# A change to a kernel

A Trainium2 kernel in raw Bass. Each change is traced through the code before it is run; then its result is given, and at the end why.

## The inputs

The reference program's inputs, by name, type and shape:

~~~text
x: float32 [16, 128, 256]
ctx_1024: float32 [16, 128, 256]
mask_SxS2_fk0: float32 [128, 128]
mask_BxS2_bf0: bool [16, 128]
L0_attn_W_in: float32 [256, 512]
L0_attn_conv_w: float32 [256, 1, 3]
L0_attn_W_B: float32 [256, 16]
L0_attn_W_C: float32 [256, 16]
L0_attn_W_delta: float32 [256, 256]
L0_attn_delta_base: float32 [256]
L0_attn_W_tau: float32 [256, 256]
L0_attn_A_log: float32 [256, 16]
L0_attn_W_out: float32 [256, 256]
L0_xattn_Wq: float32 [256, 256]
L0_xattn_bq: float32 [256]
L0_xattn_Wk: float32 [256, 256]
L0_xattn_bk: float32 [256]
L0_xattn_Wv: float32 [256, 256]
L0_xattn_bv: float32 [256]
L0_xattn_Wo: float32 [256, 256]
L0_xattn_bo: float32 [256]
L0_ffn_gate_w: float32 [256, 4]
L0_ffn_gate_b: float32 [4]
L0_ffn_sw1: float32 [2, 256, 1024]
L0_ffn_sb1: float32 [2, 1024]
L0_ffn_sw2: float32 [2, 1024, 256]
L0_ffn_sb2: float32 [2, 256]
L0_ffn_rw1: float32 [4, 256, 1024]
L0_ffn_rb1: float32 [4, 1024]
L0_ffn_rw2: float32 [4, 1024, 256]
L0_ffn_rb2: float32 [4, 256]
L1_attn_Wq: float32 [256, 512]
L1_attn_Wkv: float32 [256, 1024]
L1_attn_Wo: float32 [512, 256]
L1_xattn_W_q: float32 [256, 256]
L1_xattn_b_q: float32 [256]
L1_xattn_W_k: float32 [256, 256]
L1_xattn_b_k: float32 [256]
L1_xattn_W_v: float32 [256, 256]
L1_xattn_b_v: float32 [256]
L1_xattn_W_o: float32 [256, 256]
L1_xattn_b_o: float32 [256]
L1_ffn_Wr: float32 [8, 256]
L1_ffn_br: float32 [8]
L1_ffn_W1: float32 [8, 1024, 256]
L1_ffn_b1: float32 [8, 1024]
L1_ffn_W2: float32 [8, 256, 1024]
L1_ffn_b2: float32 [8, 256]
L1_ffn_gamma: float32 [256]
L1_ffn_beta: float32 [256]
~~~

## The kernel

This version passes the check below. Parts that the changes do not touch are left out, as marked.

~~~python
from contextlib import ExitStack
import numpy as np
import concourse.bass as bass
from concourse import mybir
ALU = mybir.AluOpType
ACT = mybir.ActivationFunctionType
AX = mybir.AxisListType
# ... lines 8 to 13 stand in the diff
KT = DM // P
GB = 4
GROUPS = TILES // GB
GT = GB * SEQ
LN_EPS = 1e-5
class Chain:
    def __init__(self, engine, sem):
        self.engine, self.sem = engine, sem
        self.done, self.base, self.inside = 0, 0, None
    def link(self, instruction):
        instruction.then_inc(self.sem, 1)
        self.done += 1
        self.engine.wait_ge(self.sem, self.base + self.done)
    def enter(self, turn, links):
        self.before, self.links = self.done, links
        self.base, self.done = turn * links + self.before, 0
    def leave(self, turns):
        assert self.done == self.links, (self.done, self.links)
        self.base, self.done = 0, self.before + turns * self.links
class Core:
    def __init__(self, nc, ctx):
        self.nc, self.ctx = nc, ctx
    def sem(self, name):
        return self.ctx.enter_context(self.nc.semaphore(name))
    def stage_sems(self, prefix, names):
        return {n: self.nc.alloc_semaphore(prefix + n) for n in names.split()}
    def retire(self, sems):
        nc, handles = self.nc, list(sems.values())
        numbers = sorted(h.num for h in handles)
        with nc.Block() as block:
            @block.sync
            def _(sp):
                at = 0
                while at < len(numbers):
                    end = at
                    while end + 1 < len(numbers) and numbers[end + 1] == numbers[end] + 1:
                        end += 1
                    sp.sem_clear(range(numbers[at], numbers[end] + 1))
                    at = end + 1
        for h in handles:
            nc.release_semaphore(h)
    def keep(self, name, shape, dt=F32):
        return self.ctx.enter_context(self.nc.sbuf_tensor(name, shape, dt))
def product(nc, out, lhs, rhs, first, last, skip=False):
    (lh, ll), (rh, rl) = lhs, rhs
    nc.tensor.matmul(out, lh, rl, start=first, stop=False, skip_group_check=skip)
    nc.tensor.matmul(out, ll, rh, start=False, stop=False, skip_group_check=skip)
    return nc.tensor.matmul(out, lh, rh, start=False, stop=last, skip_group_check=skip)
def variance(core, dve, chain, variance_ready, tiles=slice(0, TILES)):
# ... lines 63 to 70 left out
    nc.vector.scalar_tensor_tensor(out=var, in0=diff, scalar=0.25, in1=var,
                                   op0=ALU.mult, op1=ALU.add).then_inc(variance_ready, 1)
def inverse_deviation(core, pool, variance_ready, scale_ready, parts=((0, GB), (GB, TILES)), count=1):
    pool.wait_ge(variance_ready, count)
    for start, end in parts:
        core.nc.gpsimd.tensor_tensor(core.ln[:, 3, start:end], core.ln[:, 1, start:end],
                                     core.minus_half[:, start:end], ALU.pow).then_inc(scale_ready, 1)
def split_low(core, dve, raw, split, w_high, w_low):
    for i, (whole, (high, low)) in enumerate(zip(raw, split)):
        dve.wait_ge(w_high, i + 1)
        core.nc.vector.tensor_tensor(low[:], whole, high[:].bitcast(F32), ALU.subtract).then_inc(w_low, 1)
# ... lines 82 to 87 stand in the diff
    ident_set = core.sem("ident_set")
    with nc.Block() as block:
        @block.sync
        def _(sp):
            sp.dma_start(core.x[:], w["x"]).then_inc(x_in, 16)
# ... lines 93 to 98 stand in the diff
                                    fill=1.0, base=0, pattern=[[-1, P]], channel_multiplier=1)
        @block.vector
        def _(dve):
            dve.wait_ge(x_in, 16)
            for t in range(TILES):
                nc.vector.bn_stats(st[:, t, :], core.x[:, t, :])
def state_space(core, w):
    nc, x, ident = core.nc, core.x, core.ident
    STATE = w["A_log"].shape[2]
    PAIRS = STATE // 2
    PAD = SEQ + 2
    EPS_DA = 1e-6
    LEAST_A = -1e16
    with ExitStack() as ctx:
        def sb(name, shape, dt=F32):
            return ctx.enter_context(nc.sbuf_tensor("m_" + name, shape, dt))
        def ps(name, shape):
            return ctx.enter_context(nc.psum_tensor("m_" + name, shape, F32))
# ... lines 117 to 121 left out
        raw = [w_in, w_bc, w_delta, w_tau, w_out]
# ... lines 123 to 132 left out
        xnt = (sb("xnt_hi", [P, KT, GT], F32R), sb("xnt_lo", [P, KT, GT], F32R))
# ... lines 134 to 139 left out
        gate = sb("gate", [P, KT, GT])
# ... lines 141 to 162 left out
        s = core.stage_sems("m_", names)
        FRONT = 3
        def run(engine, front, slot, close, chain=None, links=0):
# ... lines 166 to 487 left out
                def layer_norm(g):
                    for t in range(GB):
                        last = nc.vector.tensor_scalar(xn[:, t, :], x[:, bass.ds(g * GB + t, 1), :].squeeze(1),
                                                       core.ln[:, 0, bass.ds(g * GB + t, 1)],
                                                       core.ln[:, 3, bass.ds(g * GB + t, 1)],
                                                       ALU.subtract, ALU.mult)
                    last.then_inc(s["xn_ready"], 1)
# ... lines 495 to 514 left out
                dve.sem_inc(s["x_updated"], 1)
# ... lines 516 to 674 left out
def cross_attention(core, w, name, masked):
    nc, x, ident = core.nc, core.x, core.ident
    HEADS, HD = 16, DM // 16
# ... lines 678 to 681 left out
    SLOTS = BATCH * ROWS
    UB = 2
    UT, US, UNITS = UB * SEQ, UB * ROWS, BATCH // UB
    TURN, USE, SCALE, HEADS_TURN, PROJECT, ADD = 2, 3, 7, 8, 9, 11
    BODY = 2 * US
    HEAD = ADD
    LOOPS = (SLOTS - HEAD) // BODY
    with ExitStack() as ctx:
        def sb(n, shape, dt=F32):
            return ctx.enter_context(nc.sbuf_tensor(f"{name}_{n}", shape, dt))
        def ps(n):
            return ctx.enter_context(nc.psum_tensor(f"{name}_{n}", [P, GT], F32))
        raw = [sb(n, [P, KT, DM]) for n in ("w_q", "w_k", "w_v", "w_o")]
# ... lines 695 to 705 left out
            keep = sb("keep", [P, TILES, SEQ])
        xn = sb("xn", [P, UB, DM])
        xnt = (sb("xnt_hi", [P, KT, UT], F32R), sb("xnt_lo", [P, KT, UT], F32R))
# ... lines 709 to 718 left out
        mixed = sb("mixed", [P, DM])
# ... lines 720 to 727 left out
        s = core.stage_sems(name + "_", names)
        LOADS = 9 + 2 * masked
        taken = s["scores_taken"] if masked else s["shift_ready"]
        def run(engine, front, step, chain=None, links=0):
# ... lines 732 to 793 left out
                pe.sem_inc(s["out_ready"], 1)
# ... lines 795 to 962 left out
                dve.sem_inc(s["x_updated"], 1)
                def layer_norm(t):
                    for b in range(UB):
                        last = nc.vector.tensor_scalar(xn[:, b, :], x[:, bass.ds(t * UB + b, 1), :].squeeze(1),
                                                       core.ln[:, 0, bass.ds(t * UB + b, 1)],
                                                       core.ln[:, 3, bass.ds(t * UB + b, 1)],
                                                       ALU.subtract, ALU.mult)
                    last.then_inc(s["xn_ready"], 1)
# ... lines 971 to 1058 left out
                        nc.vector.tensor_tensor(xb, xb, ps_p[:, DM:2 * DM], ALU.add).then_inc(s["x_updated"], 1)
# ... lines 1060 to 1070 left out
def experts(core, w, name, shared, routed, softmax_first, out=None):
    nc, x, ident = core.nc, core.x, core.ident
    final = out is not None
    E, PAIRS = shared + routed, (shared + routed) // 2
    FF = w[f"{name}_W1"].shape[3]
    FT = FF // P
    STEPS = 2 * GROUPS * FT
    UP, HID, RING = 3, 3, 4
    LAG = 3
    TOP = 2
    with ExitStack() as ctx:
        def sb(n, shape, dt=F32):
            return ctx.enter_context(nc.sbuf_tensor(f"{name}_{n}", shape, dt))
        def ps(n):
            return ctx.enter_context(nc.psum_tensor(f"{name}_{n}", [P, GT], F32))
        w_r, w_r_hi, w_r_lo = (sb(f"w_r{i}", [P, KT, P], F32R if i else F32) for i in range(3))
        logits_t = sb("logits_t", [routed, TILES * SEQ])
        b_r, b_1, b_2 = sb("b_r", [P, routed]), sb("b_1", [P, E, FT]), sb("b_2", [P, E, DM])
        before = sb("before", [P, routed, routed])
        raw = sb("raw_1", [P, KT, FF]), sb("raw_2", [P, FT, DM])
        w_1 = [(sb(f"w1_hi{j}", [P, KT, FF], F32R), sb(f"w1_lo{j}", [P, KT, FF], F32R)) for j in range(2)]
        w_2 = [(sb(f"w2_hi{j}", [P, FT, DM], F32R), sb(f"w2_lo{j}", [P, FT, DM], F32R)) for j in range(2)]
        zero = sb("zero", [P, 1, 1])
        b_now = sb("b_now", [P, 2, FT])
        xnt = (sb("xnt_hi", [P, KT, TILES * SEQ], F32R), sb("xnt_lo", [P, KT, TILES * SEQ], F32R))
        y = sb("y", [P, TILES, DM]) if final else x
        normal = [y[:, g * GB:(g + 1) * GB, :] for g in range(GROUPS)] if final else \
            [sb(f"xn{g}", [P, GB, DM]) for g in range(2)] * 2
        hid = sb("hid", [P, HID, GT])
        hid_hi, hid_lo = sb("hid_hi", [P, RING, GT], F32R), sb("hid_lo", [P, RING, GT], F32R)
        gates = sb("gates", [P, TILES, E])
        score, excess = sb("score", [P, TILES, routed]), sb("excess", [P, TILES, routed])
        rank, best = sb("rank", [P, TILES, routed]), sb("best", [P, TILES])
        above, equal = (sb(n, [P, TILES, routed, routed]) for n in ("above", "equal"))
        if final:
            gamma, beta = sb("gamma", [P, DM]), sb("beta", [P, DM])
        ps_u = [ps(f"u{i}") for i in range(UP)]
        ps_a = [[ps(f"a{i}{j}") for j in range(2)] for i in range(2)]
        ps_r = ps("r")
        ps_x = [ps_u[0:2], ps_a[0]] * 2
# ... lines 1111 to 1113 left out
        s = core.stage_sems(name + "_", names)
        SMALL = 5 + 2 * final
        def group_of(step):
            return step // (GROUPS * FT), step // FT % GROUPS, step % FT
        with nc.Block() as block:
# ... lines 1119 to 1137 left out
                pool.sem_inc(s["w_split"], 2)
# ... lines 1139 to 1143 left out
                nc.gpsimd.tensor_copy(w_r_hi[:], w_r[:]).then_inc(s["router_ready"], 1)
# ... lines 1145 to 1169 left out
                pe.sem_inc(s["down_done"], RING + GROUPS * FT)
# ... lines 1171 to 1180 left out
                def route(g):
                    pe.wait_ge(s["xn_low"], KT * g + KT)
                    if g >= 2:
                        pe.wait_ge(s["logits_copied"], g - 1)
                    for k in range(KT):
                        last = product(nc, ps_a[1][g % 2][:], [a[:, k, :] for a in (w_r_hi, w_r_lo)],
                                       [a[:, k, g * GT:(g + 1) * GT] for a in xnt], k == 0, k == KT - 1)
                    last.then_inc(s["logits_turned"], 1)
                def turn_back(g):
                    pe.wait_ge(s["logits_copied"], g + 1)
                    for t in range(GB * g, GB * g + GB):
                        last = nc.tensor.transpose(ps_r[:, t * routed:(t + 1) * routed],
                                                   logits_t[:, t * P:(t + 1) * P], ident[0:routed, 0:routed])
                    return last
# ... lines 1195 to 1231 left out
                def copy_logits(g):
                    ac.wait_ge(s["logits_turned"], g + 1)
                    nc.scalar.activation(logits_t[:, g * GT:(g + 1) * GT], ps_a[1][g % 2][0:routed, :],
                                         ACT.Copy).then_inc(s["logits_copied"], 1)
# ... lines 1236 to 1246 left out
                ac.sem_inc(s["hid_ready"], UP)
                ac.sem_inc(s["hid_high"], HID)
# ... lines 1249 to 1267 left out
            def _(dve):
# ... lines 1269 to 1272 left out
                def layer_norm(g):
                    if not final and g >= 2:
                        dve.wait_ge(s["xn_turned"], KT * (g - 1))
                    for t in range(GB):
                        last = normalise(core, normal[g][:, t, :], GB * g + t)
                    last.then_inc(s["xn_ready"], 1)
# ... lines 1279 to 1318 left out
                dve.sem_inc(s["hid_low"], HID)
                dve.sem_inc(s["acc_taken"], 2)
                FIRST_ACC = FT - 1 + LAG + 1
                BIAS_LEAD = 4
                def two_experts(e2, finish):
                    for n in range(STEPS - FT + FIRST_ACC + 1):
                        if n < STEPS:
                            dve.wait_ge(s["hid_high"], HID + e2 * STEPS + n + 1)
                            nc.vector.tensor_tensor(hid_lo[:, n % RING, :], hid[:, n % HID, :],
                                                    hid_hi[:, n % RING, :].bitcast(F32),
                                                    ALU.subtract).then_inc(s["hid_low"], 1)
                        r, late = divmod(n + BIAS_LEAD - FIRST_ACC, FT)
# ... lines 1331 to 1338 left out
                        r, late = divmod(n - FIRST_ACC, FT)
                        if late == 0 and 0 <= r < STEPS // FT:
                            q = e2 * (STEPS // FT) + r
                            j, g, _ = group_of(r * FT)
                            dve.wait_ge(s["down_done"], RING + GROUPS * FT + FT * q + FT)
                            for t in range(GB):
                                yt = y[:, g * GB + t, :]
# ... lines 1346 to 1353 left out
                        r, late = divmod(n - 5 - FIRST_ACC, FT)
# ... lines 1355 to 1362 left out
                def normalise_result(g):
                    dve.wait_ge(s["scale2_ready"], g + 1)
                    dve.wait_ge(s["beta_added"], 1)
# ... lines 1366 to 1370 left out
                    for t in range(g * GB, (g + 1) * GB):
                        last = nc.vector.scalar_tensor_tensor(out=x[:, t, :], in0=y[:, t, :],
                                                              scalar=core.ln[:, 3, t:t + 1], in1=x[:, t, :],
                                                              op0=ALU.mult, op1=ALU.add)
                    last.then_inc(s["x_updated"], 1)
                with dve.Fori(0, PAIRS - 1) as e2:
                    chain.enter(e2, STEPS // FT)
                    two_experts(e2, False)
                    chain.leave(PAIRS - 1)
                two_experts(PAIRS - 1, True)
                if final:
# ... lines 1382 to 1387 stand in the diff
    INNER = HEADS * HD
    SIDES = P // HD
    JT = INNER // P
    VW = HD + 1
    SCALE = 16.0
    LEAST_NORM, LEAST_SUM = 1e-12, 1e-6
    RING = 4
    with ExitStack() as ctx:
        def sb(n, shape, dt=F32):
            return ctx.enter_context(nc.sbuf_tensor(f"a_{n}", shape, dt))
        def ps(n):
            return ctx.enter_context(nc.psum_tensor(f"a_ps_{n}", [P, GT], F32))
        raw = [sb("w_q", [P, KT, INNER]), sb("w_kv", [P, KT, 2 * INNER]), sb("w_o", [P, JT, DM])]
# ... lines 1401 to 1405 left out
        xnt = (sb("xnt_hi", [P, KT, SEQ], F32R), sb("xnt_lo", [P, KT, SEQ], F32R))
# ... lines 1407 to 1413 left out
        mixed = sb("mixed", [P, INNER])
# ... lines 1415 to 1417 left out
        ps_x = ps("x")
# ... lines 1419 to 1423 left out
        s = core.stage_sems("a_", names)
        FIRST, PEELED, LAST = -2, 1, TILES + 1
        LOOPS = (TILES - 4) // RING
        def turns(engine, step, chain=None, links=0):
# ... lines 1428 to 1431 left out
            with engine.Fori(0, LOOPS) as g:
                if chain:
                    chain.enter(g, RING * links)
                for i in range(RING):
                    step(g * RING + PEELED + i, (PEELED + i) % RING, lambda n: True)
                if chain:
                    chain.leave(LOOPS)
            for t in range(PEELED + LOOPS * RING, LAST):
                plain(t)
        with nc.Block() as block:
            @block.sync
# ... lines 1443 to 1448 stand in the diff
                nc.gpsimd.memset(less_scale[:], -SCALE)
                nc.gpsimd.memset(minus_half[:], -0.5).then_inc(s["consts_set"], 1)
                inverse_deviation(core, pool, s["variance_ready"], s["scale_ready"])
                pool.wait_ge(s["consts_set"], 1)
                def step(t, at, on):
# ... lines 1454 to 1464 left out
            def _(pe):
                pe.wait_ge(s["consts_set"], 1)
                def step(t, at, on):
# ... lines 1468 to 1488 left out
                    if on(2):
                        pe.wait_ge(s["xn_ready"], t + 3)
                        if on(-1):
                            pe.wait_ge(s["x_updated"], t)
# ... lines 1493 to 1495 left out
                        last.then_inc(s["xn_turned"], 1)
                    if on(0):
                        pe.wait_ge(s["qt_ready"], t + 1)
                        pe.wait_ge(s["kt_ready"], t + 1)
                        for o in range(SIDES):
                            part = slice(o * HD, (o + 1) * HD)
# ... lines 1502 to 1505 left out
                    if on(2):
                        pe.wait_ge(s["xn_low"], t + 3)
                    if on(-1):
# ... lines 1509 to 1513 left out
                        last.then_inc(s["out_ready"], 1)
# ... lines 1515 to 1565 left out
            def _(dve):
# ... lines 1567 to 1573 left out
                def layer_norm(j, at):
                    nc.vector.tensor_scalar(xn[:, at % RING, :], entry(x, j), core.ln[:, 0, bass.ds(j, 1)],
                                            core.ln[:, 3, bass.ds(j, 1)], ALU.subtract,
                                            ALU.mult).then_inc(s["xn_ready"], 1)
# ... lines 1578 to 1580 left out
                dve.sem_inc(s["x_updated"], 1)
                def step(t, at, on):
# ... lines 1583 to 1606 left out
                        nc.vector.tensor_tensor(xb, xb, ps_x[:, DM:2 * DM], ALU.add).then_inc(s["x_updated"], 1)
                        dve.wait_ge(s["x_updated"], t + 1)
                        nc.vector.bn_stats(entry(core.stats, t - 1), xb)
                    if on(1):
                        dve.wait_ge(s["norm_ready"], t + 2)
                        qk_at = qk[:, (at + 1) % RING].rearrange("p a (h d) -> p (a h) d", d=HD)
                        nc.vector.tensor_tensor(qk_at, qk_at, norm[:, (at + 1) % RING].unsqueeze(2)
                                                .to_broadcast([P, 2 * HEADS, HD]), ALU.mult).then_inc(s["unit_ready"], 1)
# ... lines 1615 to 1635 left out
def rows(a):
# ... lines 1637 to 1640 left out
    at = {f"{name}_W{c}": (f"{prefix}_W{underscore}{c}", turned) for c in "qkvo"}
# ... lines 1642 to 1647 left out
LAYOUT = {
# ... lines 1649 to 1674 left out
    "e1_W1": ("L1_ffn_W1", lambda a: stacked(a.swapaxes(1, 2))),
    "e1_b1": ("L1_ffn_b1", lambda a: a.reshape(len(a), -1, P).transpose(2, 0, 1)),
    "e1_W2": ("L1_ffn_W2", lambda a: stacked(a.swapaxes(1, 2))),
    "e1_b2": ("L1_ffn_b2", as_is),
    "e1_gamma": ("L1_ffn_gamma", as_is),
    "e1_beta": ("L1_ffn_beta", as_is),
# ... lines 1681 to 1686 stand in the diff
def decoder(nc, w, out):
    with ExitStack() as ctx:
        core = Core(nc, ctx)
        core.x = core.keep("x_stream", [P, TILES, DM])
        core.stats = core.keep("stats", [P, TILES, 6])
# ... lines 1692 to 1704 stand in the diff
    nc = bacc.Bacc("TRN2", target_bir_lowering=False, num_devices=1)
    arrays, w = {}, {}
    for name, (source, lay) in LAYOUT.items():
        sources = (source,) if isinstance(source, str) else source
        arrays[name] = lay(*(np.asarray(inputs[n]) for n in sources))
    arrays = {"in_" + n: np.ascontiguousarray(a) for n, a in (arrays | constants()).items()}
# ... lines 1711 to 1716 left out
~~~

## The check

Each version is built for the chip and then run in the instruction-level simulator with its race detector on. The run must end, and the outputs must be finite and agree with the reference within bounds. A version can fail by a data race, a semaphore race, a deadlock, NaN or inf, wrong values, a read of memory that it has not written, or a refusal by the build. The simulator fills memory that was never written with NaN and refuses most reads of bytes that still belong to an earlier tile.

## Change 1, to the kernel above

~~~diff
--- before.py
+++ after.py
@@ -8,6 +8,7 @@
 F32 = mybir.dt.float32
 F32R = mybir.dt.float32r
 U8 = mybir.dt.uint8
+U32 = mybir.dt.uint32
 P = 128
 BATCH, SEQ, DM = 16, 128, 256
 TILES = BATCH
@@ -82,6 +83,9 @@
 def normalise(core, out, tile):
     return core.nc.vector.tensor_scalar(out, core.x[:, tile, :], core.ln[:, 0, tile:tile + 1],
                                         core.ln[:, 3, tile:tile + 1], ALU.subtract, ALU.mult)
+def clear_blocks(core, sp):
+    rows = core.sorted_in.rearrange("(b p) d -> p b d", p=P)
+    sp.dma_start(rows, core.zeros[:].unsqueeze(1).to_broadcast([P, rows.shape[1], DM])).then_inc(core.blocks_cleared, 16)
 def load(core, w):
     nc = core.nc
     x_in, st = core.sem("x_in"), core.stats
@@ -93,6 +97,7 @@
         @block.gpsimd
         def _(pool):
             nc.gpsimd.memset(core.minus_half[:], -0.5)
+            nc.gpsimd.memset(core.zeros[:], 0.0)
             nc.gpsimd.memset(core.ident[:], 0.0).then_inc(ident_set, 1)
             pool.wait_ge(ident_set, 1)
             nc.gpsimd.affine_select(out=core.ident[:], in_=core.ident[:], compare_op=ALU.not_equal,
@@ -1382,6 +1387,448 @@
                     normalise_result(GROUPS - 2)
                     normalise_result(GROUPS - 1)
         core.retire(s)
+def routed_experts(core, w, name, out):
+    nc, x, ident = core.nc, core.x, core.ident
+    E, TOP = w[f"{name}_W1"].shape[0], 2
+    FF = w[f"{name}_W1"].shape[3]
+    FT = FF // P
+    BT, NB = core.block_rows, core.blocks
+    LEVELS = TILES * SEQ // BT
+    UP, HID, RING = 3, 3, 4
+    LAG = 3
+    BODY = 4
+    LOOPS, REST = divmod(NB, BODY)
+    FIRST_OUT = FT - 1 + LAG + 1
+    with ExitStack() as ctx:
+        def sb(n, shape, dt=F32):
+            return ctx.enter_context(nc.sbuf_tensor(f"{name}_{n}", shape, dt))
+        def ps(n):
+            return ctx.enter_context(nc.psum_tensor(f"{name}_{n}", [P, GT], F32))
+        routed = E
+        w_r, w_r_hi, w_r_lo = (sb(f"w_r{i}", [P, KT, P], F32R if i else F32) for i in range(3))
+        logits_t = sb("logits_t", [routed, TILES * SEQ])
+        b_r = sb("b_r", [P, routed])
+        before = sb("before", [P, routed, routed])
+        upper, ones = sb("upper", [P, P]), sb("ones", [P, P])
+        levels = sb("levels", [P, E, LEVELS])
+        numbers = sb("numbers", [P, NB, E])
+        gamma, beta = sb("gamma", [P, DM]), sb("beta", [P, DM])
+        b_1, b_2 = sb("b_1", [P, BODY, FT]), sb("b_2", [P, BODY, DM])
+        raw = sb("raw_1", [P, KT, FF]), sb("raw_2", [P, FT, DM])
+        fetched = [raw[0][:].rearrange("p k (t d) -> p (k t) d", d=DM), raw[1][:]]
+        w_1 = [(sb(f"w1_hi{j}", [P, KT, FF], F32R), sb(f"w1_lo{j}", [P, KT, FF], F32R)) for j in range(2)]
+        w_2 = [(sb(f"w2_hi{j}", [P, FT, DM], F32R), sb(f"w2_lo{j}", [P, FT, DM], F32R)) for j in range(2)]
+        xnt = [(sb(f"xnt_hi{j}", [P, KT, GT], F32R), sb(f"xnt_lo{j}", [P, KT, GT], F32R)) for j in range(2)]
+        y = sb("y", [P, TILES, DM])
+        normal = [y[:, g * GB:(g + 1) * GB, :] for g in range(GROUPS)]
+        block_in = sb("block_in", [P, 2, GB, DM])
+        block_out = sb("block_out", [P, 2, GB, DM])
+        hid = sb("hid", [P, HID, GT])
+        hid_hi, hid_lo = sb("hid_hi", [P, RING, GT], F32R), sb("hid_lo", [P, RING, GT], F32R)
+        score, excess, rank = (sb(n, [P, TILES, E]) for n in ("score", "excess", "rank"))
+        best = sb("best", [P, TILES])
+        above, equal = (hid[:, i:i + 2, :].rearrange("p a (t e f) -> p (a t) e f", e=E, f=E) for i in (0, 0))
+        chosen = sb("chosen", [P, TILES + 1, E])
+        choice = sb("choice", [P, TOP, TILES, E])
+        gates = sb("gates", [P, TILES, E])
+        gate = sb("gate", [P, TOP, TILES])
+        used, start, end = (sb(n, [P, E]) for n in ("used", "start", "end"))
+        place = sb("place", [P, TILES, E])
+        full = sb("full", [P, E, LEVELS])
+        earlier = sb("earlier", [P, E, E])
+        past = sb("past", [P, NB, E])
+        row_f, row = sb("row_f", [P, TOP, TILES]), sb("row", [P, TOP, TILES], U32)
+        owner_f, owner = sb("owner_f", [P, NB]), sb("owner", [P, NB], U32)
+        ps_u = [ps(f"u{i}") for i in range(UP)]
+        ps_a = [[ps(f"a{i}{j}") for j in range(2)] for i in range(2)]
+        ps_r = ps("r")
+        ps_x = [ps_u[0:2], ps_a[0]] * 2
+        counts = ps_u[2][:, 0:(TILES + 1) * E].rearrange("p (t e) -> p t e", e=E)
+        names = ("small_loaded w1_loaded w2_loaded w_high w_split router_ready variance_ready scale_ready xn_ready "
+                 "xn_turned xn_high xn_low columns_set logits_turned logits_copied logits_ready excess_ready exp_ready "
+                 "chosen_ready counts_ready table_ready sorted_ready block_loaded block_turned block_high block_low "
+                 "up_ready hid_ready hid_high hid_low down_done out_ready out_stored out_free fetched_ready mixed "
+                 "variance2_ready scale2_ready beta_added x_updated stored chain")
+        s = core.stage_sems(name + "_", names)
+        SMALL = 9
+        def rows_of(dram, n):
+            return dram.rearrange("(b p) d -> p b d", p=P)[:, bass.ds(n * GB, GB), :]
+        def run(engine, body, chain=None, links=0):
+            with engine.Fori(0, LOOPS) as k:
+                if chain:
+                    chain.enter(k, links)
+                body(k, BODY)
+                if chain:
+                    chain.leave(LOOPS)
+            body(LOOPS, REST)
+        def steps(k, size):
+            return [(i, k * (BODY * FT) + i) for i in range(size * FT + FIRST_OUT - FT + 1)]
+        def more(k, size, j):
+            return size == BODY or j + 1 < size
+        with nc.Block() as block:
+            @block.sync
+            def _(sp):
+                sp.dma_start(w_r[:, :, 0:routed], w[f"{name}_Wr"]).then_inc(s["small_loaded"], 16)
+                for t, n in ((before, "before"), (upper, "upper"), (levels, "levels"), (numbers, "numbers")):
+                    sp.dma_start(t[:], w[f"{name}_{n}"]).then_inc(s["small_loaded"], 16)
+                for t, n in ((b_r, "br"), (gamma, "gamma"), (beta, "beta")):
+                    sp.dma_start(t[:], w[f"{name}_{n}"].partition_broadcast(P)).then_inc(s["small_loaded"], 16)
+                sp.wait_ge(s["table_ready"], 1)
+                def body(k, size):
+                    for j in range(size):
+                        n = k * BODY + j
+                        e = sp.value_load(owner[0:1, bass.ds(n, 1)], min_val=0, max_val=E - 1)
+                        sp.wait_ge(s["w_split"], 4 * n + 2)
+                        sp.dma_start(raw[0][:], w[f"{name}_W1"][bass.ds(e, 1)].squeeze(0)).then_inc(s["w1_loaded"], 16)
+                        sp.dma_start(b_1[:, j, :], w[f"{name}_b1"][:, bass.ds(e, 1), :].squeeze(1)).then_inc(s["w1_loaded"], 16)
+                        sp.wait_ge(s["w_split"], 4 * n + 4)
+                        sp.dma_start(raw[1][:], w[f"{name}_W2"][bass.ds(e, 1)].squeeze(0)).then_inc(s["w2_loaded"], 16)
+                        sp.dma_start(b_2[:, j, :], w[f"{name}_b2"][bass.ds(e, 1)].squeeze(0).partition_broadcast(P)
+                                     ).then_inc(s["w2_loaded"], 16)
+                        sp.wait_ge(s["sorted_ready"], 16 * TOP * TILES)
+                        sp.wait_ge(s["block_turned"], KT * n + KT)
+                        sp.dma_start(block_in[:, j % 2], rows_of(core.sorted_in, n)).then_inc(s["block_loaded"], 16)
+                run(sp, body)
+                for g in range(GROUPS):
+                    sp.wait_ge(s["x_updated"], g + 1)
+                    sp.dma_start(out[:, g * GB:(g + 1) * GB, :],
+                                 x[:, g * GB:(g + 1) * GB, :]).then_inc(s["stored"], 16)
+                sp.wait_ge(s["stored"], 16 * GROUPS)
+            @block.gpsimd
+            def _(pool):
+                nc.gpsimd.memset(ones[:], 1.0)
+                nc.gpsimd.memset(chosen[:, TILES:, :], 0.0)
+                nc.gpsimd.memset(w_r[:, :, routed:], 0.0).then_inc(s["columns_set"], 1)
+                inverse_deviation(core, pool, s["variance_ready"], s["scale_ready"])
+                pool.wait_ge(s["columns_set"], 1)
+                pool.wait_ge(s["small_loaded"], 16 * (SMALL - 1))
+                nc.gpsimd.tensor_copy(w_r_hi[:], w_r[:]).then_inc(s["router_ready"], 1)
+                pool.wait_ge(s["router_ready"], 1)
+                nc.gpsimd.tensor_tensor(w_r_lo[:], w_r[:], w_r_hi[:].bitcast(F32),
+                                        ALU.subtract).then_inc(s["router_ready"], 1)
+                pool.wait_ge(core.blocks_cleared, 16)
+                pool.wait_ge(s["table_ready"], 1)
+                for t in range(TILES):
+                    for c in range(TOP):
+                        nc.gpsimd.indirect_dma_start(core.sorted_in, bass.IndirectOffsetOnAxis(ap=row[:, c, t:t + 1], axis=0),
+                                                     y[:, t, :], None).then_inc(s["sorted_ready"], 16)
+                nc.gpsimd.tensor_tensor(x[:], x[:], beta[:].unsqueeze(1).to_broadcast([P, TILES, DM]),
+                                        ALU.add).then_inc(s["beta_added"], 1)
+                pool.wait_ge(s["out_stored"], 16 * NB)
+                pool.wait_ge(s["w_split"], 4 + 4 * NB)
+                for g in range(GROUPS):
+                    if g >= 2:
+                        pool.wait_ge(s["mixed"], g - 1)
+                    for t in range(GB):
+                        for c in range(TOP):
+                            nc.gpsimd.indirect_dma_start(
+                                fetched[g % 2][:, TOP * t + c, :], None, core.sorted_out,
+                                bass.IndirectOffsetOnAxis(ap=row[:, c, g * GB + t:g * GB + t + 1], axis=0)
+                            ).then_inc(s["fetched_ready"], 16)
+                    if g:
+                        inverse_deviation(core, pool, s["variance2_ready"], s["scale2_ready"],
+                                          (((g - 1) * GB, g * GB),), g)
+                inverse_deviation(core, pool, s["variance2_ready"], s["scale2_ready"],
+                                  ((TILES - GB, TILES),), GROUPS)
+            @block.tensor
+            def _(pe):
+                pe.sem_inc(s["down_done"], RING)
+                pe.sem_inc(s["block_turned"], 2 * KT)
+                pe.wait_ge(s["router_ready"], 2)
+                def turn(g):
+                    pe.wait_ge(s["xn_ready"], g + 1)
+                    if g >= 2:
+                        pe.wait_ge(s["xn_low"], KT * (g - 1))
+                    for k in range(KT):
+                        for t in range(GB):
+                            last = nc.tensor.transpose(ps_x[g][k][:, t * P:(t + 1) * P],
+                                                       normal[g][:, t, k * P:(k + 1) * P], ident[:])
+                        last.then_inc(s["xn_turned"], 1)
+                def route(g):
+                    pe.wait_ge(s["xn_low"], KT * g + KT)
+                    if g >= 2:
+                        pe.wait_ge(s["logits_copied"], g - 1)
+                    for k in range(KT):
+                        last = product(nc, ps_a[1][g % 2][:], [a[:, k, :] for a in (w_r_hi, w_r_lo)],
+                                       [a[:, k, :] for a in xnt[g % 2]], k == 0, k == KT - 1)
+                    last.then_inc(s["logits_turned"], 1)
+                def turn_back(g):
+                    pe.wait_ge(s["logits_copied"], g + 1)
+                    for t in range(GB * g, GB * g + GB):
+                        last = nc.tensor.transpose(ps_r[:, t * routed:(t + 1) * routed],
+                                                   logits_t[:, t * P:(t + 1) * P], ident[0:routed, 0:routed])
+                    return last
+                turn(0)
+                turn(1)
+                for g in range(GROUPS):
+                    route(g)
+                    if g + 2 < GROUPS:
+                        turn(g + 2)
+                    if g:
+                        turn_back(g - 1)
+                turn_back(GROUPS - 1).then_inc(s["logits_ready"], 1)
+                pe.wait_ge(s["chosen_ready"], 1)
+                nc.tensor.matmul(counts.rearrange("p t e -> p (t e)"), upper[:], chosen[:].rearrange("p t e -> p (t e)"),
+                                 start=True, stop=False, skip_group_check=True)
+                for t in range(TILES):
+                    after = TILES - t
+                    last = nc.tensor.matmul(counts[:, t + 1:, :], ones[:],
+                                            chosen[:, t:t + 1, :].to_broadcast([P, after, E]),
+                                            start=False, stop=t == TILES - 1, skip_group_check=True)
+                last.then_inc(s["counts_ready"], 1)
+                def turn_block(n, j, k, first=False):
+                    if k == 0:
+                        pe.wait_ge(s["block_loaded"], 16 * n + 16)
+                        if not first:
+                            pe.wait_ge(s["block_low"], KT * n)
+                    else:
+                        pe.wait_ge(s["block_low"], KT * n + k)
+                    for t in range(GB):
+                        last = nc.tensor.transpose(ps_r[:, t * P:(t + 1) * P],
+                                                   block_in[:, j % 2, t, k * P:(k + 1) * P], ident[:])
+                    last.then_inc(s["block_turned"], 1)
+                for k in range(KT):
+                    turn_block(0, 0, k, True)
+                def body(b, size):
+                    for i, m in steps(b, size):
+                        j, f = divmod(i, FT)
+                        n = b * BODY + j
+                        if j < size:
+                            if f == 0:
+                                pe.wait_ge(s["w_split"], 4 + 4 * n + 2)
+                                pe.wait_ge(s["block_low"], KT * n + KT)
+                            pe.wait_ge(s["hid_ready"], m + 1)
+                            for k in range(KT):
+                                last = product(nc, ps_u[i % UP][:], [a[:, k, f * P:(f + 1) * P] for a in w_1[j % 2]],
+                                               [a[:, k, :] for a in xnt[j % 2]], k == 0, k == KT - 1)
+                            last.then_inc(s["up_ready"], 1)
+                        d = i - LAG
+                        if 0 <= d < size * FT:
+                            j2, f2 = divmod(d, FT)
+                            n2 = b * BODY + j2
+                            if f2 == 0:
+                                pe.wait_ge(s["w_split"], 4 + 4 * n2 + 4)
+                                pe.wait_ge(s["out_ready"], n2 + 1)
+                            pe.wait_ge(s["hid_low"], HID + m - LAG + 1)
+                            for t in range(GB):
+                                acc = ps_a[j2 % 2][t // 2][:, (t % 2) * DM:(t % 2 + 1) * DM]
+                                last = product(nc, acc, [a[:, d % RING, t * P:(t + 1) * P] for a in (hid_hi, hid_lo)],
+                                               [a[:, f2, :] for a in w_2[j2 % 2]], f2 == 0 and t % 2 == 0,
+                                               f2 == FT - 1, skip=True)
+                            last.then_inc(s["down_done"], 1)
+                        if f in (1, 3) and j < size and more(b, size, j):
+                            turn_block(n + 1, j + 1, f // 2)
+                run(pe, body)
+            @block.scalar
+            def _(ac):
+                nc.scalar.preload_act_table(ACT.Exp)
+                def copy_logits(g):
+                    ac.wait_ge(s["logits_turned"], g + 1)
+                    nc.scalar.activation(logits_t[:, g * GT:(g + 1) * GT], ps_a[1][g % 2][0:routed, :],
+                                         ACT.Copy).then_inc(s["logits_copied"], 1)
+                for g in range(GROUPS):
+                    if g >= 2:
+                        copy_logits(g - 2)
+                    for k in range(KT):
+                        ac.wait_ge(s["xn_turned"], KT * g + k + 1)
+                        nc.scalar.activation(xnt[g % 2][0][:, k, :], ps_x[g][k][:], ACT.Copy).then_inc(s["xn_high"], 1)
+                copy_logits(GROUPS - 2)
+                copy_logits(GROUPS - 1)
+                ac.wait_ge(s["excess_ready"], 1)
+                nc.scalar.activation(excess[:], excess[:], ACT.Exp).then_inc(s["exp_ready"], 1)
+                ac.sem_inc(s["hid_ready"], UP)
+                ac.sem_inc(s["hid_high"], HID)
+                ac.sem_inc(s["out_free"], 2)
+                nc.scalar.preload_act_table(ACT.Relu)
+                def weights_high(n, j, q):
+                    loaded = s["w1_loaded"] if q < 2 else s["w2_loaded"]
+                    ac.wait_ge(loaded, 32 * n + 32)
+                    hi, whole = (w_1 if q < 2 else w_2)[j % 2][0][:], raw[q // 2][:]
+                    a = q % 2
+                    part = slice(a * (hi.shape[1] // 2), (a + 1) * (hi.shape[1] // 2))
+                    nc.scalar.activation(hi[:, part], whole[:, part], ACT.Copy).then_inc(s["w_high"], 1)
+                def block_high(n, j, k):
+                    ac.wait_ge(s["block_turned"], 2 * KT + KT * n + k + 1)
+                    nc.scalar.activation(xnt[j % 2][0][:, k, :], ps_r[:], ACT.Copy).then_inc(s["block_high"], 1)
+                for q in range(4):
+                    weights_high(0, 0, q)
+                for k in range(KT):
+                    block_high(0, 0, k)
+                def body(b, size):
+                    for i, m in steps(b, size):
+                        j, f = divmod(i, FT)
+                        n = b * BODY + j
+                        if j < size:
+                            ac.wait_ge(s["up_ready"], m + 1)
+                            ac.wait_ge(s["hid_low"], m + 1)
+                            nc.scalar.activation(hid[:, i % HID, :], ps_u[i % UP][:], ACT.Relu,
+                                                 bias=b_1[:, j, f:f + 1]).then_inc(s["hid_ready"], 1)
+                        if 0 <= i - 1 < size * FT:
+                            ac.wait_ge(s["hid_ready"], UP + m)
+                            ac.wait_ge(s["down_done"], m)
+                            nc.scalar.activation(hid_hi[:, (i - 1) % RING, :], hid[:, (i - 1) % HID, :],
+                                                 ACT.Copy).then_inc(s["hid_high"], 1)
+                        if j < size and more(b, size, j):
+                            if f in (2, 4):
+                                block_high(n + 1, j + 1, f // 2 - 1)
+                            if f >= 4:
+                                weights_high(n + 1, j + 1, f - 4)
+                        if i >= FIRST_OUT and (i - FIRST_OUT) % FT == 0:
+                            j2 = (i - FIRST_OUT) // FT
+                            n2 = b * BODY + j2
+                            ac.wait_ge(s["out_ready"], 2 + n2 + 1)
+                            ac.dma_start(rows_of(core.sorted_out, n2), block_out[:, j2 % 2]).then_inc(s["out_stored"], 16)
+                            ac.wait_ge(s["out_stored"], 16 * n2 + 16)
+                            ac.sem_inc(s["out_free"], 1)
+                run(ac, body)
+            @block.vector
+            def _(dve):
+                chain = Chain(dve, s["chain"])
+                link = chain.link
+                variance(core, dve, chain, s["variance_ready"])
+                dve.wait_ge(s["scale_ready"], 1)
+                def layer_norm(g):
+                    for t in range(GB):
+                        last = normalise(core, normal[g][:, t, :], GB * g + t)
+                    last.then_inc(s["xn_ready"], 1)
+                layer_norm(0)
+                dve.wait_ge(s["scale_ready"], 2)
+                for g in range(GROUPS):
+                    if g + 1 < GROUPS:
+                        layer_norm(g + 1)
+                    for k in range(KT):
+                        dve.wait_ge(s["xn_high"], KT * g + k + 1)
+                        nc.vector.tensor_tensor(xnt[g % 2][1][:, k, :], ps_x[g][k][:],
+                                                xnt[g % 2][0][:, k, :].bitcast(F32), ALU.subtract).then_inc(s["xn_low"], 1)
+                dve.wait_ge(s["small_loaded"], 16 * (SMALL - 1))
+                dve.wait_ge(s["logits_ready"], 1)
+                wide = [P, TILES, E]
+                link(nc.vector.tensor_tensor(score[:], ps_r[:, 0:TILES * E].rearrange("p (t e) -> p t e", e=E),
+                                             b_r[:].unsqueeze(1).to_broadcast(wide), ALU.add))
+                link(nc.vector.tensor_reduce(best[:], score[:], AX.X, ALU.max))
+                nc.vector.tensor_tensor(excess[:], score[:], best[:].unsqueeze(2).to_broadcast(wide),
+                                        ALU.subtract).then_inc(s["excess_ready"], 1)
+                square = [P, TILES, E, E]
+                other = score[:].unsqueeze(2).to_broadcast(square)
+                own = score[:].unsqueeze(3).to_broadcast(square)
+                link(nc.vector.tensor_tensor(equal, other, own, ALU.is_equal))
+                link(nc.vector.tensor_tensor(equal, equal, before[:].unsqueeze(1).to_broadcast(square), ALU.mult))
+                link(nc.vector.tensor_reduce(rank[:], equal, AX.X, ALU.add))
+                link(nc.vector.tensor_tensor(above, other, own, ALU.is_gt))
+                link(nc.vector.tensor_reduce(place[:], above, AX.X, ALU.add))
+                link(nc.vector.tensor_tensor(rank[:], rank[:], place[:], ALU.add))
+                nc.vector.tensor_scalar(chosen[:, 0:TILES, :], rank[:], float(TOP), None,
+                                        ALU.is_lt).then_inc(s["chosen_ready"], 1)
+                dve.wait_ge(s["chosen_ready"], 1)
+                for c in range(TOP):
+                    last = nc.vector.tensor_scalar(choice[:, c], rank[:], float(c), None, ALU.is_equal)
+                link(last)
+                dve.wait_ge(s["exp_ready"], 1)
+                link(nc.vector.tensor_tensor(excess[:], chosen[:, 0:TILES, :], excess[:], ALU.mult))
+                link(nc.vector.tensor_reduce(best[:], excess[:], AX.X, ALU.add))
+                link(nc.vector.reciprocal(best[:], best[:]))
+                link(nc.vector.tensor_tensor(gates[:], excess[:], best[:].unsqueeze(2).to_broadcast(wide), ALU.mult))
+                for c in range(TOP):
+                    link(nc.vector.tensor_tensor(excess[:], choice[:, c], gates[:], ALU.mult))
+                    link(nc.vector.tensor_reduce(gate[:, c], excess[:], AX.X, ALU.add))
+                dve.wait_ge(s["counts_ready"], 1)
+                link(nc.vector.tensor_tensor(full[:], counts[:, TILES, :].unsqueeze(2).to_broadcast([P, E, LEVELS]),
+                                             levels[:], ALU.is_gt))
+                link(nc.vector.tensor_reduce(used[:], full[:], AX.X, ALU.add))
+                link(nc.vector.tensor_tensor(earlier[:], before[:], used[:].unsqueeze(1).to_broadcast([P, E, E]),
+                                             ALU.mult))
+                link(nc.vector.tensor_reduce(start[:], earlier[:], AX.X, ALU.add))
+                link(nc.vector.tensor_tensor(end[:], start[:], used[:], ALU.add))
+                link(nc.vector.tensor_scalar(start[:], start[:], float(BT), None, ALU.mult))
+                link(nc.vector.tensor_tensor(place[:], counts[:, 0:TILES, :], start[:].unsqueeze(1).to_broadcast(wide),
+                                             ALU.add))
+                for c in range(TOP):
+                    link(nc.vector.tensor_tensor(excess[:], choice[:, c], place[:], ALU.mult))
+                    link(nc.vector.tensor_reduce(row_f[:, c], excess[:], AX.X, ALU.add))
+                nc.vector.tensor_copy(row[:], row_f[:])
+                link(nc.vector.tensor_tensor(past[:], numbers[:], end[:].unsqueeze(1).to_broadcast([P, NB, E]), ALU.is_ge))
+                link(nc.vector.tensor_reduce(owner_f[:], past[:], AX.X, ALU.add))
+                link(nc.vector.tensor_scalar(owner_f[:], owner_f[:], float(E - 1), None, ALU.min))
+                nc.vector.tensor_copy(owner[:], owner_f[:]).then_inc(s["table_ready"], 1)
+                dve.sem_inc(s["w_split"], 4)
+                dve.sem_inc(s["hid_low"], HID)
+                dve.sem_inc(s["out_ready"], 2)
+                def weights_low(n, j, q):
+                    dve.wait_ge(s["w_high"], 4 * n + q + 1)
+                    high, low = (w_1 if q < 2 else w_2)[j % 2]
+                    size = high.shape[1] // 2
+                    part = slice(q % 2 * size, (q % 2 + 1) * size)
+                    nc.vector.tensor_tensor(low[:, part], raw[q // 2][:, part], high[:, part].bitcast(F32),
+                                            ALU.subtract).then_inc(s["w_split"], 1)
+                def block_low(n, j, k):
+                    dve.wait_ge(s["block_high"], KT * n + k + 1)
+                    nc.vector.tensor_tensor(xnt[j % 2][1][:, k, :], ps_r[:], xnt[j % 2][0][:, k, :].bitcast(F32),
+                                            ALU.subtract).then_inc(s["block_low"], 1)
+                for q in range(4):
+                    weights_low(0, 0, q)
+                for k in range(KT):
+                    block_low(0, 0, k)
+                def body(b, size):
+                    for i, m in steps(b, size):
+                        j, f = divmod(i, FT)
+                        n = b * BODY + j
+                        if j < size:
+                            dve.wait_ge(s["hid_high"], HID + m + 1)
+                            nc.vector.tensor_tensor(hid_lo[:, i % RING, :], hid[:, i % HID, :],
+                                                    hid_hi[:, i % RING, :].bitcast(F32),
+                                                    ALU.subtract).then_inc(s["hid_low"], 1)
+                        if j < size and more(b, size, j):
+                            if f in (2, 4):
+                                block_low(n + 1, j + 1, f // 2 - 1)
+                            if f >= 4:
+                                weights_low(n + 1, j + 1, f - 4)
+                        if i >= FIRST_OUT and (i - FIRST_OUT) % FT == 0:
+                            j2 = (i - FIRST_OUT) // FT
+                            n2 = b * BODY + j2
+                            dve.wait_ge(s["down_done"], RING + FT * n2 + FT)
+                            dve.wait_ge(s["out_free"], n2 + 1)
+                            for h in range(2):
+                                last = nc.vector.tensor_tensor(
+                                    block_out[:, j2 % 2, 2 * h:2 * h + 2, :],
+                                    ps_a[j2 % 2][h][:].rearrange("p (t d) -> p t d", d=DM),
+                                    b_2[:, j2, :].unsqueeze(1).to_broadcast([P, 2, DM]), ALU.add)
+                            last.then_inc(s["out_ready"], 1)
+                run(dve, body)
+                def mix(g):
+                    dve.wait_ge(s["fetched_ready"], 16 * TOP * GB * (g + 1))
+                    for c in range(TOP):
+                        for t in range(GB):
+                            yt = y[:, g * GB + t, :]
+                            last = nc.vector.scalar_tensor_tensor(
+                                out=yt, in0=fetched[g % 2][:, TOP * t + c, :],
+                                scalar=gate[:, c, g * GB + t:g * GB + t + 1], in1=yt, op0=ALU.mult, op1=ALU.add)
+                        if c == 0:
+                            link(last)
+                    last.then_inc(s["mixed"], 1)
+                    dve.wait_ge(s["mixed"], g + 1)
+                    for t in range(g * GB, (g + 1) * GB):
+                        last = nc.vector.bn_stats(core.stats[:, t, :], y[:, t, :])
+                    link(last)
+                    variance(core, dve, chain, s["variance2_ready"], slice(g * GB, (g + 1) * GB))
+                def normalise_result(g):
+                    dve.wait_ge(s["scale2_ready"], g + 1)
+                    dve.wait_ge(s["beta_added"], 1)
+                    for t in range(g * GB, (g + 1) * GB):
+                        last = nc.vector.scalar_tensor_tensor(out=y[:, t, :], in0=y[:, t, :],
+                                                              scalar=core.ln[:, 0, t:t + 1], in1=gamma[:],
+                                                              op0=ALU.subtract, op1=ALU.mult)
+                    link(last)
+                    for t in range(g * GB, (g + 1) * GB):
+                        last = nc.vector.scalar_tensor_tensor(out=x[:, t, :], in0=y[:, t, :],
+                                                              scalar=core.ln[:, 3, t:t + 1], in1=x[:, t, :],
+                                                              op0=ALU.mult, op1=ALU.add)
+                    last.then_inc(s["x_updated"], 1)
+                for g in range(GROUPS):
+                    mix(g)
+                    if g:
+                        normalise_result(g - 1)
+                normalise_result(GROUPS - 1)
+        core.retire(s)
 def self_attention(core, w):
     nc, x, ident = core.nc, core.x, core.ident
     HEADS, HD = 8, 64
@@ -1443,6 +1890,7 @@
             def _(sp):
                 for t, n in zip(raw, ("Wq", "Wkv", "Wo")):
                     sp.dma_start(t[:], w[f"a_{n}"]).then_inc(s[f"{n}_loaded"], 16)
+                clear_blocks(core, sp)
             @block.gpsimd
             def _(pool):
                 nc.gpsimd.memset(v[:, :, :, HD:VW], 1.0)
@@ -1681,6 +2129,10 @@
 }
 def constants():
     at = {"side": np.kron(np.eye(P // 16), np.ones((16, 1))).astype(np.float32)}
+    at["e1_upper"] = np.triu(np.ones((P, P), np.float32), 1)
+    at["e1_levels"] = np.broadcast_to(np.arange(TILES * SEQ // GT, dtype=np.float32) * GT, (P, 8, TILES * SEQ // GT))
+    blocks = (2 * TILES * SEQ + 8 * (GT - 1)) // GT
+    at["e1_numbers"] = np.broadcast_to(np.arange(blocks, dtype=np.float32)[:, None], (P, blocks, 8))
     for name, n in (("e0", 4), ("e1", 8)):
         at[f"{name}_before"] = np.broadcast_to(np.tril(np.ones((n, n), np.float32), -1), (P, n, n))
     return at
@@ -1692,13 +2144,20 @@
         core.ln = core.keep("ln", [P, 4, TILES])
         core.minus_half = core.keep("minus_half", [P, TILES])
         core.ident = core.keep("ident", [P, P])
+        experts_1, core.block_rows = w["e1_W1"].shape[0], GT
+        core.blocks = (2 * TILES * SEQ + experts_1 * (GT - 1)) // GT
+        core.sorted_in, core.sorted_out = (
+            nc.dram_tensor(name, (core.blocks * GT, DM), F32, kind="Internal").ap()
+            for name in ("sorted_in", "sorted_out"))
+        core.zeros = core.keep("zeros", [P, DM])
+        core.blocks_cleared = core.sem("blocks_cleared")
         load(core, w)
         state_space(core, w)
         cross_attention(core, w, "x0", masked=False)
         experts(core, w, "e0", shared=2, routed=4, softmax_first=True)
         self_attention(core, w)
         cross_attention(core, w, "x1", masked=True)
-        experts(core, w, "e1", shared=0, routed=8, softmax_first=False, out=out)
+        routed_experts(core, w, "e1", out)
 def kernel(**inputs):
     import concourse.bacc as bacc
     from concourse.bass_utils import run_bass_kernel_spmd
~~~

### Trace

1. The diff, in order.
- `U32` is added.
- `clear_blocks` issues one DMA from `core.zeros` to `core.sorted_in`, with +16 on `blocks_cleared`.
- `load` gains a memset of `zeros`.
- `routed_experts` is new, with its own SBUF tensors, 8 PSUM banks (`u0..u2`, `a00..a11`, `r`) and about 43 semaphores.
- `self_attention`'s sync block calls `clear_blocks`.
- `constants` gains `e1_upper`, `e1_levels` and `e1_numbers`.
- `decoder` allocates two DRAM tensors, `zeros` and `blocks_cleared`, and calls the new stage.

2. Sizes. `fetched` needs KT * FF / DM = 8 rows of 256 = TOP * GB, so FF = 1024 and FT = 8. NB = (4096 + 8 * 511) // 512 = 15, so LOOPS = 3, REST = 3 and FIRST_OUT = 11. SBUF bytes per partition: kept tensors 18624; router and small constants through `b_2` 19456; raw 16384; split weights 65536; `xnt` 16384; `y` 16384; block buffers 16384; hid buffers 22528; routing tables about 5.7 K. The sum is about 197 K against about 208 KiB (212992) usable. It fits.

3. Is the router table right? `upper` is strictly upper, so lhsT.T @ chosen counts earlier rows. The `ones` products add tile t to columns t+1..16, which is 16 - t of 17. Column 16 of `chosen` is the memset zero, so `counts[:, 16]` holds the total. Levels 0, 512, 1024 and 1536 with `is_gt` give the ceiling of count / 512. `before` gives the starts, `numbers >= end` gives the owner, capped at 7. The order of uses is linked: `end` is made before `start` is scaled. `above` and `equal` share `hid[:, 0:2]`, but `equal` is reduced into `rank` under a link before `above` is written. Values are right.

4. Constants and small loads. Eight DMAs go to `small_loaded`, and the wait is `16 * (SMALL - 1)` = 128, the full count. `upper` reaches PE through Pool's wait and `router_ready` 2. The counts bank `ps_u[2]` is separate from the turning banks.

5. Clearing and scattering. `zeros` is written in `load`, an earlier block. Pool waits `blocks_cleared` 16 before any scatter, so clear and scatter are ordered. The 32 scatters name distinct rows, and sync waits for all 512 of `sorted_ready`. `row` is written before `owner`, whose copy increments `table_ready`. The offsets are ready.

6. Does the body break rings of 3? 32 is not a multiple of 3: step 30 uses slot 0, and step 32 (i = 0) uses slot 0 again. PE at m = 32 waits `hid_ready` 33, which guarantees only relu 29. However, PE at i = 34 of the previous body waited `hid_low` >= 3 + 34 - 3 + 1 = 35, so low 31 is done. Relu 32 waits `up_ready` 33, which follows that. Drained, so closed.

7. Weights. W1 of n waits `w_split` 4n+2: at n = 0 it is met by `sem_inc` 4, at n = 1 it needs 6, two quarters of block 0. ACT writes `w_2[(j+1)%2]` at f = 6 after `down_done` >= m, meaning downs through 8j+1, past the last down of n-1. `b_2` slot j is rewritten for n+4 after `weights_low(n+3, 3)`, long after block n's output at f = 3 of n+1. Accumulators: n2 = 2 waits `out_ready` 3, that is, block 0 evacuated. `block_out` n2 = 2 waits `out_free` 3, one store finished. The last body runs i = 0..27 and its last output is at 27. All hold.

8. Is `block_loaded` counted safely? For n = 0 sync waits `block_turned` 2, initially 4, and issues `block_in[:, 0]`. For n = 1 it waits `w_split` 6 and 8, and `block_turned` 4. The initial 4 meets the last one. `weights_low(0, 0..3)` brings `w_split` to 8, and DVE runs these before `block_low(0, 0, 0)`, without needing `block_in` 0. So the load of block 1 can be issued while the load of block 0 is in flight, both adding to `block_loaded`. PE's `turn_block(0, 0, 0, True)` waits only `16 * n + 16` = 16. The Trainium skill's DMA page says a DMA's 16 is made of single increments from engines finishing independently, and that two DMAs in flight sharing a semaphore can pass such a wait before the first has landed. Nothing else orders load 0 before the transposes. This wait can be met by different increments.

9. Middle trip for the same semaphore: W1 of n+1 waits for `weights_low(n, 1)`, run at f = 5 of block n-1, after both `block_low` of n. So load n is consumed before load n+1 for n >= 1. Only the first pair is exposed.

10. The fetches at the end. Pool issues 8 gathers for g = 0; then g = 1 has no wait (`if g >= 2`), and 8 more go to the same `fetched_ready`. DVE's `mix(0)` waits 128. Increments of the second eight can fill the count while a gather of the first eight is unfinished. For g = 2, `mixed` 1 is awaited, yet the eight of g = 1 may be in flight beside it, and `mix(1)` waits 256. The same fault recurs. Same-queue issue order does not close it, as the skill denies completion order between DMAs.

11. Remaining order at the tail: `inverse_deviation` for g-1 follows fetch g, DVE does mix(g) then normalise(g-1), and fetch 2 needs only mix(0). No cycle. `fetched` reuses `raw` after `w_split` 4 + 60 = 64, all lows done. `out_stored` 240 covers all 15 stores. `x += beta` is followed by `beta_added` before DVE reads `x`.

12. Weighing. Space, table values, rings and hand-offs hold. Two semaphores admit mixed increments: `block_loaded` at the first pair, met first, and `fetched_ready` between groups. If the detector treats one queue's DMAs as finishing in order, both would be accepted; nothing printed shows that. The forecast is a semaphore race, first at the wait for 16 on `block_loaded`.

Verdict before the run: it fails with a semaphore race (chance of passing: 36 in 100).

### Result

The version failed with a semaphore race.

~~~text
SemaphoreRace: PE (I-11440) waits for semaphore $173 e1_block_loaded >= 16, which can be met by SP (I-10862) (incremented it to 16) and also by SP (I-10910) (incremented it to 32): on hardware the wait may pass after either.
~~~

## Trying a fix

Step 8 found it: PE's I-11440 is the first `turn_block`'s wait for 16 on `e1_block_loaded`; SP's I-10862 and I-10910 are loads 0 and 1. Load 1 must follow load 0's landing. Step 10's `fetched_ready` has the same slip and needs the same order.

~~~diff
--- before.py
+++ after.py
@@ -1489,4 +1489,5 @@
                         sp.wait_ge(s["block_turned"], KT * n + KT)
                         sp.dma_start(block_in[:, j % 2], rows_of(core.sorted_in, n)).then_inc(s["block_loaded"], 16)
+                        sp.wait_ge(s["block_loaded"], 16 * n + 16)
                 run(sp, body)
                 for g in range(GROUPS):
@@ -1520,4 +1521,6 @@
                     if g >= 2:
                         pool.wait_ge(s["mixed"], g - 1)
+                    if g:
+                        pool.wait_ge(s["fetched_ready"], 16 * TOP * GB * g)
                     for t in range(GB):
                         for c in range(TOP):
~~~

SP now issues load n+1 only after all 16 (n+1) increments have come, and Pool issues group g only after 128 g. Later increments thus follow the counted ones, so both waits are unambiguous. Neither new wait needs anything but DMAs already issued, so no cycle arises, and no space is added. The remaining risk is a hidden second fault, most of all among the 32 scatters into `sorted_in`, which are unordered with one another but name distinct rows. Chance of passing: 77 in 100.

The patched version deadlocked.

~~~text
DeadlockException: Deadlock detected!
simulate(): machine quiescent with 30 timeline(s) still parked — deadlock:
  core 0 I-11244: parked on SemWait { wait: SyncWait { sync_type: semaphore, id: 183, ant_name: Some("e1_out_stored"), wait_mode: sem_ge_imm, wait_value: Some(240), wait_reg: None }, receive_overhead_ns: 8 }
  core 0 I-11831: parked on DeviceAcquire { device: Engine { engine: PE, component: WAIT_STAGE }, role: OTHER, parts: DeviceParts { mask: 65535, mode: 0 } }
  core 0 I-11831: parked on SemWait { wait: SyncWait { sync_type: semaphore, id: 180, ant_name: Some("e1_hid_low"), wait_mode: sem_ge_reg, wait_value: None, wait_reg: Some("PE_tmp_11821") }, receive_overhead_ns: 29 }
  core 0 I-11832: parked on DeviceAcquire { device: Engine { engine: PE, component: WAIT_STAGE }, role: OTHER, parts: DeviceParts { mask: 65535, mode: 0 } }
[cut]
~~~

### A second try, on top of the first

The first race no longer appears; a deadlock that it had stopped short of now shows. PE's I-11831 is likely `hid_low`'s wait in `body`, and I-11244 Pool's wait for all 240 of `out_stored`; the rest is cut. In step `i = FIRST_OUT = 11`, ACT waits `out_ready` 3 for block 0. DVE gives it at 11 after its low part 11, which waits `hid_high` for 11. ACT casts step 11 only at `i = 12`, behind its own wait. ACT and DVE thus wait for each other, and PE then lacks low 11. The repair must store after that cast: one step later, where `hid_high` for 11 precedes the store. The last output falls on the last step, so `steps` needs one more.

~~~diff
--- before.py
+++ after.py
@@ -1463,5 +1463,5 @@
             body(LOOPS, REST)
         def steps(k, size):
-            return [(i, k * (BODY * FT) + i) for i in range(size * FT + FIRST_OUT - FT + 1)]
+            return [(i, k * (BODY * FT) + i) for i in range(size * FT + FIRST_OUT - FT + 2)]
         def more(k, size, j):
             return size == BODY or j + 1 < size
@@ -1677,5 +1677,5 @@
                             if f >= 4:
                                 weights_high(n + 1, j + 1, f - 4)
-                        if i >= FIRST_OUT and (i - FIRST_OUT) % FT == 0:
+                        if i > FIRST_OUT and (i - FIRST_OUT) % FT == 1:
                             j2 = (i - FIRST_OUT) // FT
                             n2 = b * BODY + j2
~~~

Stores now stand at 12, 20, 28 and 36 of a full body and at 12, 20 and 28 of the last, so all 15 remain. DVE's output at 11 needs only low 11 and downs up to 7, both supplied before ACT waits. The added step does nothing on PE or DVE. `out_free` still has a block of slack. The remaining risk is a fault later in the stage that this deadlock hid, such as in the gathers or the mixing. Chance of passing: 76 in 100.

The patched version passed the check.

The run confirms both repairs together: neither the race nor the deadlock shows; no chip ran it. No hunk was tested alone, `fetched_ready`'s included. The wait behind load 0 also holds block 1's weight loads until load 0 has landed, which is more order than needed; behind loads 1 to 13 it delays no DMA, since by step 9 the next block's weight loads already follow them. "Load 1 must follow load 0's landing": with a semaphore for each buffer it need not. "must store after that cast": DVE's output could instead precede low 11. "needs only low 11 and downs": `out_free` too, already met.

## Why change 1 failed

The first rule comes from the message and the DMA page: a wait for at least a count shows that the counted DMAs have landed only if every other increment of that semaphore is ordered after the wait, or after the increments that the wait counts. Nothing protected these lines before the change: the stage and its block loads are new.

The second rule comes from the program order that the deadlock exposes: an engine's wait may not need, through any other engine, an event that the same engine supplies only later in its own code.

A chip could be harmed by the first fault: the DMA page reports stale partitions on trn2 when two DMAs in flight share a semaphore, so PE could transpose rows that have not landed. No chip run is shown.

The trace in hindsight. Step 8 decided the first fault. Step 9 holds: for n >= 1, `weights_low(n, 1)` at f = 5 follows both `block_low` of block n, so only the first pair is exposed.

The doubt in step 12, whether the detector takes one queue's DMAs as finishing in order, is settled for these SP loads: it does not. Step 12's claim that hand-offs hold is false. "All hold" in step 7 is true of the orders listed there, but does not show that the engines make progress. That step counted `out_free` and the place of the last output, but did not follow `out_ready` from ACT's wait to DVE's output and back through `hid_high` to ACT's next step. The race stopped the run before this showed.

Step 10's second fault stands in the code: groups 0 and 1 add 128 each to `fetched_ready` with no wait between, and `mix(0)` waits for 128. It was not run to a message. The patched version has Pool wait for `16 * TOP * GB * g` before group g.

To carry over. When a double-buffered DMA stream uses one semaphore, compute what the issuer's waits need for the second load with the initial credits included; if they need neither the first load to have landed nor the consumer to have waited for it, the consumer's first wait can be met by increments from either. Then follow each wait in a pipelined step through the other engines' program order, and see that it does not come back to a later step of the waiting engine.
